# A change to a kernel

A Trainium2 kernel in raw Bass. Each change is traced through the code before it is run; then its result is given, and at the end why.

## The inputs

From the reference program:

~~~python
kernel_name = 'mk_conv_seq_d2_conv_nhwc256_r4_bc0e19'
~~~

The reference program's inputs, by name, type and shape:

~~~text
x: float32 [16, 56, 56, 64]
L0_conv_gamma: float32 [64]
L0_conv_beta: float32 [64]
L1_conv_n1_g: float32 [64]
L1_conv_n1_b: float32 [64]
L1_conv_n2_g: float32 [64]
L1_conv_n2_b: float32 [64]
L1_conv_w1: float32 [2, 8, 8, 8]
L1_conv_b1: float32 [2, 8, 8]
L1_conv_w2: float32 [2, 8, 8, 8]
L1_conv_b2: float32 [2, 8, 8]
L1_conv_mw1: float32 [64, 256]
L1_conv_mb1: float32 [256]
L1_conv_mw2: float32 [256, 64]
L1_conv_mb2: float32 [64]
~~~

## The kernel

This version passes the check below. Parts that the changes do not touch are left out, as marked.

~~~python
from contextlib import ExitStack
import numpy as np
import concourse.bass as bass
from concourse import mybir
F32 = mybir.dt.float32
F32R = mybir.dt.float32r
I32 = mybir.dt.int32
ALU = mybir.AluOpType
ACT = mybir.ActivationFunctionType
AX_X = mybir.AxisListType.X
B, H, W, C = 16, 56, 56, 64
N_TOK = B * H * W
NB = 8
BS = C // NB
HID = 4 * C
KF = H // 2 + 1
PAIRS = B // 2
ROWS = 2 * H
FREE = W * C
WP = W // 2
CH = C // 2
KR = 2 * KF
KHP = (KF + 1) // 2
SPEC = KF * KF
EPS_COV, EPS_LN, LAM = 1e-3, 1e-5, 0.01
HH = HID // 2
RSQRT_GUESS = 1597463007.0
SLICES = 7
SW = W // SLICES
S1, S2, L1, L2, INVW, FIN, B_CHUNKS = 0, 8, 16, 24, 32, 40, 48
A_CHUNKS = 14
BANK_X, BANK_M, BANK_HID = 0, 3, 4
def first(i):
    return i == 0
def last_pair(i):
    return i == PAIRS - 1
L1_DVE = (1, 3, 5, 7)
B_READERS = [("act",)] * B_CHUNKS
# ... lines 39 to 43 left out
def b_done(who, k):
    return sum(who in readers for readers in B_READERS[:k + 1])
B_ACT, B_DVE = (b_done(who, B_CHUNKS - 1) for who in ("act", "dve"))
X_BESIDE = {1: [[0], [], [1], []], 2: [[2], [], [3], []], 3: [[4], [5], [6], []]}
def x_bank(i, k):
    if i == 0:
        return 5 + k % 2
    return BANK_M if i == 1 and k % 2 == 1 else BANK_X
def before_in_bank(banks):
    last = {b: k for k, b in enumerate(banks)}
    out = []
    for k, b in enumerate(banks):
        out.append((last[b], k <= last[b] and b not in banks[:k]))
        last[b] = k
    return out
B_BANK = [(1, 2, 4, 5, 6, 7)[k % 6] if k < L2 else 1 + k % 2 for k in range(B_CHUNKS)]
FIRST_WHITEN = (0, 1, 2, 3, 4, 5, 6)
Y0_DVE = 40
WIDE = 4
ORDER = (4, 0, 1, 2, 3, 5, 6, 7)
WHITEN = (BANK_X,) * 5 + (1, 2)
B_BEFORE = before_in_bank(B_BANK)
def mlp_order(i):
    order = [("n2", 0), ("n2", 1)] if last_pair(i) else [("n2", 0)]
    for s in range(SLICES):
        order += [("hid", s, m, v) for m in range(2) for v in range(2)]
        if last_pair(i):
            order += [("out", s - 2)] * (s > 1) + [("mlp", s - 1)] * (s > 0) + [("n2", s + 2)] * (s < SLICES - 2)
        else:
            order += [("mlp", s - 1)] * (s > 0) + [("n2", s + 1)] * (s < SLICES - 1) + [("out", s - 1)] * (s > 0)
    if last_pair(i):
        return order + [("mlp", SLICES - 1), ("out", SLICES - 2), ("out", SLICES - 1)]
    return order + [("mlp", SLICES - 1), ("out", SLICES - 1)]
def mlp_bank(i, what):
    if what[0] == "hid":
        return BANK_HID + 2 * what[2] + what[3]
    if last_pair(i):
        return {"n2": BANK_X, "mlp": (BANK_M, 2)[what[1] % 2], "out": 1}[what[0]]
    return BANK_X if i == PAIRS - 2 and what == ("out", SLICES - 2) else BANK_M
class MlpChunks:
    def __init__(self, i):
        self.order = mlp_order(i)
        self.at = {what: k for k, what in enumerate(self.order)}
        self.bank = [mlp_bank(i, what) for what in self.order]
        self.before = before_in_bank(self.bank)
        self.act_done = {what: n + 1 for n, what in enumerate(what for what in self.order if what[0] != "out")}
CH_MLP = [MlpChunks(i) for i in range(PAIRS)]
C_CHUNKS = len(CH_MLP[0].order)
C_ACT, C_DVE = len(CH_MLP[0].act_done), SLICES
def out_done(s):
    return s + 1
CONST_COLS = {"ident": 128, "below": C, "minus": C, "f1": 2 * KR, "f2": 4 * KF, "invw": 112, "invh": 2 * ROWS,
              "mask1": 256, "mask2": 128}
PARAM_COLS = {"w1": 512, "w2": 256, "mw1": HID, "mw2": 2 * C, "beta": C, "g1": C, "b1": C, "mb2": 1,
              "fb2": 128, "gamma": 1, "g2": 1, "b2": 1, "fb1": 2, "mb1": 2, "g1c": 2, "b1c": 2}
def offsets(cols):
    at, out = 0, {}
    for name, n in cols.items():
        out[name] = (at, at + n)
        at += n
    return out, at
def build(nc, x, consts, params, out):
# ... lines 106 to 109 left out
    with ExitStack() as ctx:
        def sb(name, shape, dtype=F32):
            return ctx.enter_context(nc.sbuf_tensor(name, shape, dtype))
        def sem(name):
            return ctx.enter_context(nc.semaphore(name))
        cst = sb("cst", [128, c_n])
        prm = sb("prm", [128, p_n])
        def cc(name, rows=128):
            return cst[0:rows, c_at[name][0]:c_at[name][1]]
        def pp(name, rows=128):
            return prm[0:rows, p_at[name][0]:p_at[name][1]]
        ident = cc("ident")
        wy = sb("wy", [128, 128])
        w1s = sb("w1s", [128, 512])
# ... lines 124 to 128 left out
        CW = 130
# ... lines 130 to 147 left out
        psum = ctx.enter_context(nc.psum_tensor("psum", [128, 8, 512], F32))
        s_ident, s_cst, s_prm, s_x = sem("s_ident"), sem("s_cst"), sem("s_prm"), [sem(f"s_x{j}") for j in range(4)]
        s_ones, s_pilot, s_pilot_sb = sem("s_ones"), sem("s_pilot"), sem("s_pilot_sb")
# ... lines 151 to 153 left out
        s_dve, s_pe = sem("s_dve"), sem("s_pe")
# ... lines 155 to 178 left out
        DV_IDENT = 3
        DV_GRAM = DV_IDENT + 3
        DV_ROW = DV_GRAM + 1
        DV_NEG = DV_ROW + 2
        DV_COV = DV_NEG + 2
        DV_ELIM = DV_COV + 4 * (C - 1) - 1
        DV_DIAG = DV_ELIM + 3
        DV_W = DV_DIAG + 1 + 3 * 3 + 2
        DV_WY = DV_W + 2
# ... lines 188 to 199 left out
        stored = [sem("stored0"), sem("stored1")]
        bank = [psum[:, j, :] for j in range(8)]
        u_v = u_r[0:ROWS, :].rearrange("p (m j) -> p m j", j=CH)
        g_v = u_r[:, 0:FREE].rearrange("p (m h w j) -> p m h w j", m=2, h=2, w=W)
# ... lines 204 to 211 left out
        def quarter(q, cols):
            return slice(q * WP // 4 * cols, (q + 1) * WP // 4 * cols)
        def bc(ap2, n):
            return ap2.unsqueeze(2).broadcast_to((ROWS, n, C))
        def row(name, n):
            return pp(name, ROWS).unsqueeze(1).broadcast_to((ROWS, n, C))
        def half_h(k):
            return h_nat.rearrange("p (j w h) -> p j w h", j=CH, h=2)[:, :, k * WP:(k + 1) * WP, :]
        def row_h(name):
            return pp(name, ROWS).rearrange("p (j h) -> p j h", h=2).unsqueeze(2).broadcast_to((ROWS, CH, WP, 2))
        def layer_1_parts(k):
            part, half, b = k // 4, k // 2 % 2, k % 2
            a, z = L1_PARTS[part]
            t = bank[B_BANK[L1 + k]][:, 0:(z - a) * KF]
            return [(o_v[C * b:C * b + C, half, s, a:z, :], t[C * s:C * s + C, :].rearrange("p (k w) -> p k w", w=KF),
                     pp("fb1")[C * s:C * s + C, half:half + 1]) for s in range(2)]
        with nc.Block() as block:
# ... lines 229 to 247 left out
                def load(p):
                    src = x_v[ORDER[p]]
                    sp.dma_start(xin[:], src).then_inc(x_in, 16)
                def store(p, s):
                    sp.wait_ge(c_dve, p * C_DVE + out_done(s))
                    o = out_v[ORDER[p]]
                    sp.dma_start(o[:, s * SW * C:(s + 1) * SW * C], oslice[:, s % 2, :]).then_inc(stored[s % 2], 16)
# ... lines 255 to 281 left out
                def scale_and_bias(i):
                    h4 = h_nat.rearrange("p (j w h) -> p j w h", j=CH, h=2)
                    g, b = (pp(name, ROWS).rearrange("p (j h) -> p j h", h=2).unsqueeze(2).broadcast_to((ROWS, CH, W, 2))
                            for name in ("g1", "b1"))
                    pool.wait_ge(norm1_step, 4 * i + 4)
                    nc.gpsimd.tensor_tensor(h4, h4, g, ALU.mult).then_inc(h_scaled, 1)
                    pool.wait_ge(h_scaled, i)
                    nc.gpsimd.tensor_tensor(h4, h4, b, ALU.add).then_inc(h_ready, 1)
                def first_residual():
                    h4 = h_nat.rearrange("p (j w h) -> p j w h", j=CH, h=2)
                    y3, r3 = (t.rearrange("p (w c) -> p w c", c=C) for t in (ybuf[:], rf[0]))
                    pool.wait_ge(norm1_step, 4)
                    nc.gpsimd.tensor_tensor(r3, y3, row("b1", W), ALU.add).then_inc(r_begun, 1)
                    pool.wait_ge(pe_b, S2)
                    nc.gpsimd.tensor_tensor(h4, h4, pp("g1", ROWS).rearrange("p (j h) -> p j h", h=2).unsqueeze(2)
                                            .broadcast_to((ROWS, CH, W, 2)), ALU.mult).then_inc(h0_scaled, 1)
                    pool.wait_ge(r_begun, 1)
                    pool.wait_ge(h0_scaled, 1)
                    nc.gpsimd.tensor_tensor(r4[0], r4[0], h_tok, ALU.add).then_inc(r_ready, 1)
                def residual(i):
                    pool.wait_ge(h_ready, i)
                    for k in range(2):
                        ws = slice(k * WP, (k + 1) * WP)
                        if i > 1:
                            pool.wait_ge(c_dve, (i - 2) * C_DVE + out_done(3 + 3 * k))
                        nc.gpsimd.tensor_tensor(r4[i % 2][:, ws], h_tok[:, ws], y4[:, ws], ALU.add).then_inc(r_ready, 1)
                def shrunk_sum(i):
                    for c in range(8):
                        half, k = c // 4, c % 4
                        n = L2_KH[k] * C
                        pool.wait_ge(shrunk, i * 8 + c + 1)
                        yk = y_w[:, half, 8 * k:8 * k + L2_KH[k]]
                        a, b = (m[:, c % L2_BUFS, 0:n].rearrange("p (k b j) -> p k b j", b=2, j=CH) for m in (layer2, clamped))
                        nc.gpsimd.tensor_tensor(yk, a, b, ALU.subtract).then_inc(y_ready, 1)
# ... lines 316 to 326 left out
            def _(dve):
                def rsqrt_newton(r, v, t, link):
                    link(nc.vector.tensor_scalar(r.bitcast(I32), v.bitcast(I32), -0.5, RSQRT_GUESS, ALU.mult, ALU.add))
                    for _ in range(3):
                        link(nc.vector.tensor_tensor(t, r, r, ALU.mult))
                        link(nc.vector.scalar_tensor_tensor(t, v, -0.5, t, ALU.mult, ALU.mult))
                        link(nc.vector.scalar_tensor_tensor(r, t, 1.5, r, ALU.add, ALU.mult))
                def covariance_and_factor():
                    count = [0]
                    def link(ins, wait=True):
                        ins.then_inc(s_dve, 1)
                        count[0] += 1
                        if wait:
                            dve.wait_ge(s_dve, count[0])
# ... lines 341 to 344 left out
                    def centred(t, cols_out, cols_in):
                        n = (cols_in.stop - cols_in.start) // (2 * C)
                        return nc.vector.tensor_tensor(
                            cent[t % 2][:, cols_out].rearrange("p (w k) -> p w k", k=CW)[:, :, 1:1 + 2 * C].rearrange("p w (t c) -> p w t c", t=2),
                            xbuf[t % 4][:, cols_in].rearrange("p (w t c) -> p w t c", t=2, c=C),
                            pilot[0:ROWS, :].unsqueeze(1).unsqueeze(1).broadcast_to((ROWS, n, 2, C)),
                            ALU.subtract)
                    def centre(t):
                        dve.wait_ge(s_x[t % 4], 16 * (t // 4) + (0 if t % 4 == 0 else 16))
                        if t >= 2:
                            dve.wait_ge(s_gram, t - 1)
                        centred(t, slice(0, WP * CW), slice(0, FREE)).then_inc(s_cent, 1)
# ... lines 357 to 362 left out
                    dve.wait_ge(s_ident, 16)
                    link(nc.vector.tensor_copy(elim[:, 0, C:2 * C], ident[0:C, 0:C]), wait=False)
                    link(nc.vector.tensor_copy(elim[:, 1, C:2 * C], ident[0:C, 0:C]), wait=False)
                    link(nc.vector.tensor_scalar(eps_i[:], ident[0:C, 0:C], EPS_COV, None, ALU.mult))
                    assert count[0] == DV_IDENT
                    dve.wait_ge(s_gram, PAIRS - 2)
# ... lines 369 to 406 left out
                    for j in range(2):
                        link(nc.vector.tensor_tensor(ediag[:, j::2], elim[:, j, j:C:2], ident[0:C, j:C:2], ALU.mult))
                    link(nc.vector.reduce_sum(scol[:, 1:2], ediag[:], AX_X))
                    assert count[0] == DV_DIAG
# ... lines 411 to 422 left out
                def folded_weights():
                    dve.wait_ge(s_mlp_ps, 2)
                    nc.vector.tensor_tensor(hbias[:], hb_ps, pp("mb1"), ALU.add).then_inc(s_mlp, 1)
                    nc.vector.scalar_tensor_tensor(mw1s[:], mwm_ps, -float(ROWS) / C, mw1s[:], ALU.mult, ALU.add).then_inc(s_mlp, 1)
                def masked_weights():
                    dve.wait_ge(s_cst, 16)
                    for s in range(2):
                        for h in range(2):
                            cols = slice(256 * s + 128 * h, 256 * s + 128 * h + 128)
                            nc.vector.tensor_tensor(w1s[:, cols], pp("w1")[:, cols], cc("mask1")[:, 128 * s:128 * s + 128],
                                                    ALU.mult).then_inc(s_masked, 1)
                    for h in range(2):
                        nc.vector.tensor_tensor(w2s[:, 128 * h:128 * h + 128], pp("w2")[:, 128 * h:128 * h + 128], cc("mask2"),
                                                ALU.mult).then_inc(s_masked, 1)
                LN_LINKS = (17, 15)
                def stat_w(src, ws):
                    for w in ws:
                        last = nc.vector.bn_stats(stats[:, w, :], src[:, w * C:(w + 1) * C])
                    return last
# ... lines 442 to 444 left out
                    def link(ins):
                        ins.then_inc(ln_step[ln], 1)
                        count[0] += 1
                        return count[0]
                    def need(n):
                        dve.wait_ge(ln_step[ln], i * LN_LINKS[ln] + n + (LN_LINKS[ln] if half == 1 else 0))
# ... lines 451 to 466 left out
                def norm_count(i, n):
                    return i * 4 + n
                def half_w(t, k):
                    return t[:, k * WP * C:(k + 1) * WP * C].rearrange("p (w c) -> p w c", c=C)
                def multiply_rstd(i, k):
                    nc.vector.tensor_tensor(half_w(n2, k), half_w(rf[i % 2], k), bc(small[:, 8, k * WP:(k + 1) * WP], WP),
                                            ALU.mult).then_inc(n2_ready, 1)
                def ln1_stats(i, parts):
                    dve.wait_ge(whitened, (i + 1) * 7)
                    for q in parts:
                        last = stat_w(ybuf, range(7 * q, 7 * q + 7))
                        if q == 7:
                            last.then_inc(ln_step[0], 1)
                def ln1_subtract(i, k):
                    ws = slice(k * WP, (k + 1) * WP)
                    if i == 1 and k == 0:
                        dve.wait_ge(r_ready, 1)
                    nc.vector.tensor_tensor(h_tok[:, ws], ybuf[:].rearrange("p (w j h) -> p w j h", j=CH, h=2)[:, ws],
                                            small[:, 0, ws].unsqueeze(2).unsqueeze(2).broadcast_to((ROWS, WP, CH, 2)),
                                            ALU.subtract).then_inc(norm1_step, 1)
                def ln1_rstd(i, k):
                    dve.wait_ge(norm1_step, norm_count(i, 2 * k + 1))
                    nc.vector.tensor_tensor(half_h(k), half_h(k),
                                            small[:, 3, k * WP:(k + 1) * WP].unsqueeze(1).unsqueeze(3).broadcast_to((ROWS, CH, WP, 2)),
                                            ALU.mult).then_inc(norm1_step, 1)
                def ln2(i):
                    mean_rstd(i, 1)
                    if i < PAIRS - 2:
                        ev_whiten(i + 2, [0])
                    for k in range(2):
                        multiply_rstd(i, k)
                def ev_whiten(i, ks):
                    if i == 1:
                        dve.wait_ge(r_begun, 1)
                    else:
                        dve.wait_ge(r_ready, 2 * i - 1)
                    for k in ks:
                        dve.wait_ge(pe_a, i * A_CHUNKS + 7 + k + 1)
                        nc.vector.tensor_tensor(
                            ybuf[:, k * 512:(k + 1) * 512].rearrange("p (w c) -> p w c", c=C),
                            bank[WHITEN[k]][0:ROWS, :].rearrange("p (w c) -> p w c", c=C),
                            row("beta", 8), ALU.add).then_inc(whitened, 1)
                def ev_layer_1(i):
                    for k in L1_DVE:
                        dve.wait_ge(pe_b, i * B_CHUNKS + L1 + k + 1)
                        for dst, src, bias in layer_1_parts(k):
                            last = nc.vector.tensor_scalar(dst, src, bias, 0.0, ALU.add, ALU.max)
                        last.then_inc(b_dve, 1)
                def ev_layer_2(i, cs):
                    for c in cs:
                        half, k = c // 4, c % 4
                        dve.wait_ge(pe_b, i * B_CHUNKS + L2 + c + 1)
                        if c >= L2_BUFS or i > 0:
                            dve.wait_ge(y_ready, i * 8 + c - L2_BUFS + 1)
                        n = L2_KH[k] * C
                        nc.vector.tensor_tensor(
                            layer2[:, c % L2_BUFS, 0:n].rearrange("p (k m) -> p k m", m=C),
                            bank[B_BANK[L2 + c]][:, 0:n].rearrange("p (k m) -> p k m", m=C),
                            pp("fb2")[:, C * half:C * half + C].unsqueeze(1).broadcast_to((128, n // C, C)),
                            ALU.add).then_inc(b_dve, 1)
                        dve.wait_ge(b_dve, i * B_DVE + b_done("dve", L2 + c))
                        nc.vector.tensor_scalar(clamped[:, c % L2_BUFS, 0:n], layer2[:, c % L2_BUFS, 0:n], LAM, -LAM,
                                                ALU.min, ALU.max).then_inc(shrunk, 1)
                def ev_mlp(i, s):
                    k = CH_MLP[i].at["out", s]
                    dve.wait_ge(pe_c, i * C_CHUNKS + k + 1)
                    uses = 4 if s % 2 == 0 else 3
                    if s >= 2 or i > 0:
                        dve.wait_ge(stored[s % 2], 16 * (i * uses + s // 2))
                    nc.vector.tensor_tensor(
                        oslice[:, s % 2, :].rearrange("p (w h j) -> p w h j", h=2, j=CH),
                        bank[CH_MLP[i].bank[k]][0:ROWS, :].rearrange("p (w h j) -> p w h j", h=2, j=CH),
                        rf[i % 2][:, s * SW * C:(s + 1) * SW * C].rearrange("p (w j h) -> p w h j", h=2, j=CH),
                        ALU.add).then_inc(c_dve, 1)
                def ev_inv_h(i, ks):
                    for k in ks:
                        if k == 0:
                            dve.wait_ge(r_ready, 2 * i + 1)
                        dve.wait_ge(pe_b, i * B_CHUNKS + FIN + k + 1)
                        q, h, c2 = k // 4, k // 2 % 2, k % 2
                        r = rf[i % 2].rearrange("p (w d j h) -> p w d j h", j=CH // 2, d=2, h=2)[:, q * WP:(q + 1) * WP, c2, :, h]
                        nc.vector.tensor_tensor(r, bank[B_BANK[FIN + k]][0:ROWS, 0:7 * C].rearrange("p (w j) -> p w j", w=WP),
                                                r, ALU.add).then_inc(b_dve, 1)
                def ln2_stats(i, k):
                    dve.wait_ge(b_dve, i * B_DVE + b_done("dve", FIN + 4 * (k // 4) + 3))
                    last = stat_w(rf[i % 2], range(7 * k, 7 * k + 7))
                    if k == 7 or k == 3 and last_pair(i):
                        last.then_inc(ln_step[1], 1)
                def step(i, ahead, behind):
                    def slice_(s, e0, e1, e2, e3):
                        e0()
                        e1()
                        e2()
                        if behind and s > 0:
                            ev_mlp(i - 1, s - 1)
                        e3()
                    def next_(what, *args):
                        if ahead:
                            what(i + 1, *args)
                    if behind:
                        ln2_stats(i - 1, 4)
                        if i > 1:
                            ev_mlp(i - 2, SLICES - 1)
                        for k in range(5, 8):
                            ln2_stats(i - 1, k)
                        ln2(i - 1)
                    next_(ev_whiten, [1] if behind else [0, 1])
                    ev_layer_1(i)
                    if i == 0:
                        folded_weights()
                    slice_(0, lambda: next_(ev_whiten, [2, 3, 4]), lambda: next_(ev_whiten, [5]),
                           lambda: next_(ev_whiten, [6]), lambda: next_(ln1_stats, [0]))
                    slice_(1, lambda: ev_layer_2(i, [0]), lambda: (ev_layer_2(i, [1]), next_(ln1_stats, [1])),
                           lambda: ev_layer_2(i, [2]), lambda: (ev_layer_2(i, [3]), next_(ln1_stats, [2])))
                    slice_(2, lambda: (ev_layer_2(i, [4]), next_(ln1_stats, [3])),
                           lambda: (ev_layer_2(i, [5]), next_(ln1_stats, [4])),
                           lambda: ev_layer_2(i, [6]), lambda: (ev_layer_2(i, [7]), next_(ln1_stats, [5])))
                    slice_(3, lambda: next_(ln1_stats, [6, 7]), lambda: next_(mean_rstd, 0),
                           lambda: next_(ln1_subtract, 0), lambda: None)
                    slice_(4, lambda: next_(ln1_rstd, 0), lambda: next_(ln1_subtract, 1), lambda: None,
                           lambda: next_(ln1_rstd, 1))
                    slice_(5, lambda: ev_inv_h(i, [0, 1]), lambda: None, lambda: ev_inv_h(i, [2, 3]), lambda: None)
                    if ahead:
                        slice_(6, lambda: ev_inv_h(i, [4, 5]), lambda: (ln2_stats(i, 0), ln2_stats(i, 1)),
                               lambda: ev_inv_h(i, [6, 7]), lambda: (ln2_stats(i, 2), ln2_stats(i, 3)))
                def last_mlp(i):
                    for k in range(4):
                        ln2_stats(i, k)
                    ev_inv_h(i, [4, 5])
                    mean_rstd(i, 1, 0)
                    multiply_rstd(i, 0)
                    ev_mlp(i - 1, SLICES - 2)
                    ev_inv_h(i, [6, 7])
                    ev_mlp(i - 1, SLICES - 1)
                    for k in range(4, 8):
                        ln2_stats(i, k)
                    mean_rstd(i, 1, 1)
                    multiply_rstd(i, 1)
                    for s in range(SLICES):
                        ev_mlp(i, s)
                def first_h():
                    for k in range(7):
                        dve.wait_ge(whitened, k + 1)
                        last = stat_w(ybuf, range(8 * k, 8 * k + 8))
                    last.then_inc(ln_step[0], 1)
                    mean_rstd(0, 0)
                    late, early = slice(Y0_DVE, W), slice(0, Y0_DVE)
                    nc.vector.scalar_tensor_tensor(small[:, 4, late], small[:, 0, late], -1.0, small[:, 3, late],
                                                   ALU.mult, ALU.mult).then_inc(h0_shift, 1)
                    y4 = ybuf[:].rearrange("p (w j h) -> p w j h", j=CH, h=2)
                    mean, rstd = (small[:, j, early].unsqueeze(2).unsqueeze(2).broadcast_to((ROWS, Y0_DVE, CH, 2)) for j in (0, 3))
                    nc.vector.tensor_tensor(h_tok[:, early], y4[:, early], mean, ALU.subtract).then_inc(h0_sub, 1)
                    dve.wait_ge(h0_sub, 1)
                    nc.vector.tensor_tensor(h_tok[:, early], h_tok[:, early], rstd, ALU.mult).then_inc(norm1_step, 2)
                    masked_weights()
                covariance_and_factor()
                first_h()
                step(0, True, False)
                for i in range(1, PAIRS - 1):
                    step(i, True, True)
                step(PAIRS - 1, False, True)
                last_mlp(PAIRS - 1)
            @block.tensor
            def _(pe):
                def covariance():
                    pe.wait_ge(s_ones, 1)
                    pe.wait_ge(s_first[0], 16)
                    nc.tensor.matmul(pil, pilot_w[:], xin[:, 0:C], start=True, stop=True).then_inc(s_pilot, 1)
                    def gram_tile(t):
                        for w in range(WP):
                            if t in (0, PAIRS - 1) and w % 7 == 0 and w < 21:
                                pe.wait_ge(s_cent_part, w // 7 + (1 if t == 0 else 4))
                            if w == (21 if t in (0, PAIRS - 1) else 0):
                                pe.wait_ge(s_cent, t + 1)
                            pair = cent[t % 2][:, w * CW:w * CW + CW]
                            if t < WIDE:
                                last = nc.tensor.matmul(gram, pair[:, 1:1 + 2 * C], pair, start=(t == 0 and w == 0), stop=False,
                                                        skip_group_check=True)
                                continue
                            for v in range(2):
                                cols = slice(v * (C + 1), (v + 1) * (C + 1))
                                last = nc.tensor.matmul(gram[C * v:C * v + C, cols], pair[:, 1 + C * v:1 + C * v + C], pair[:, cols],
                                                        start=False, stop=False, skip_group_check=True)
                        last.then_inc(s_gram, 1)
                    for t in range(PAIRS):
                        gram_tile(t)
                        if t == 0:
                            pe.wait_ge(s_beta, 16)
                            pe.wait_ge(s_ones, MEMSETS)
                            for k in range(5):
                                beta_rows(k)
                        if 4 <= t < PAIRS - 1:
                            transpose_x(0, ((0, 1, 2), (3, 4), (5, 6))[t - 4])
                    pe.wait_ge(s_ident, 16)
                    pe.wait_ge(a_act, 7)
                    pe.wait_ge(s_dve, DV_GRAM - 1)
                    nc.tensor.matmul(row_ps, gtmp[:, C:C + 1], ident[0:C, 0:C], start=True, stop=True).then_inc(s_pe, 1)
                    pe.wait_ge(s_dve, DV_ROW)
                    nc.tensor.matmul(outer_ps, rowd[:, 0:C], rowd[:, 0:C], start=True, stop=True).then_inc(s_pe, 1)
                def mean_column():
                    pe.wait_ge(s_dve, DV_COV)
                    nc.tensor.matmul(mcol_ps, rowd[:, 2 * C:4 * C], ident[0:1, 0:1], start=True, stop=True).then_inc(s_negm, 1)
                def beta_rows(k):
                    nc.tensor.matmul(bank[FIRST_WHITEN[k]][0:ROWS, :], one_row[:],
                                     beta_row[:].unsqueeze(1).broadcast_to((1, 8, C)), start=True, stop=False,
                                     skip_group_check=True)
                def folded_weights():
                    pe.wait_ge(s_mw1, 1)
                    pe.wait_ge(a_act, 2 * 7)
                    for m in range(2):
                        last = nc.tensor.matmul(hb_ps[:, m:m + 1], pp("mw1", C)[:, HH * m:HH * m + HH], pp("b2", C),
                                                start=True, stop=True)
                    last.then_inc(s_mlp_ps, 1)
                    nc.tensor.matmul(mwm_ps, pilot_w[0:C, :], mw1s[0:C, :], start=True, stop=True).then_inc(s_mlp_ps, 1)
                def keep_streaming(k):
                    for part in ((0, C), (C, 0), (C, C)):
                        rows, cols = (slice(at, at + C) for at in part)
                        t = bank[7] if part[0] else bank[5 + k % 2]
                        nc.tensor.matmul(t[cols, 128:128 + 128], ident[rows, 0:C], ident[rows, 0:128], start=True, stop=True,
                                         skip_group_check=True)
                def factor():
                    for k in range(C - 1):
                        j = max(k - 1, 0)
                        rows = elim[:, j % 2, k:k + C + 1]
                        pe.wait_ge(s_dve, DV_COV + 4 * j)
                        one = nc.tensor.matmul(rowk_ps[k % 2], ident[0:C, k:k + 1].broadcast_to((C, C)), rows,
                                               start=True, stop=(k == 0))
                        if k > 2:
                            keep_streaming(k)
                        if k > 0:
                            pe.wait_ge(s_dve, DV_COV + 4 * j + 2)
                            one = nc.tensor.matmul(rowk_ps[k % 2], ahead_v[:, j % 2:j % 2 + 1].broadcast_to((C, C)),
                                                   rows, start=False, stop=True)
                        one.then_inc(s_pe, 1)
                        if k == 0:
                            mean_column()
                        if k == 2:
                            pe.wait_ge(s_negm, 2)
                        if 2 < k < C - 2:
                            keep_streaming(k)
                    pe.wait_ge(s_dve, DV_ELIM)
                    for k in (5, 6):
                        beta_rows(k)
                    pe.wait_ge(s_negm, 2)
                    pe.wait_ge(s_dve, DV_W)
                    nc.tensor.transpose(wt_ps, ediag[:], ident[0:C, 0:C]).then_inc(s_pe, 1)
                def free_b(i, k):
                    j, earlier = B_BEFORE[k]
                    if earlier:
                        if B_BANK[k] >= BANK_HID and i > 1:
                            pe.wait_ge(c_act, (i - 2) * C_ACT + CH_MLP[i - 2].act_done["hid", SLICES - 1, 1, 1])
                        if i == 0:
                            return bank[B_BANK[k]]
                        i = i - 1
                    if "act" in B_READERS[j]:
                        pe.wait_ge(b_act, i * B_ACT + b_done("act", j))
                    if "dve" in B_READERS[j]:
                        pe.wait_ge(b_dve, i * B_DVE + b_done("dve", j))
                    return bank[B_BANK[k]]
                def free_c(i, what):
                    mine = CH_MLP[i]
                    j, earlier = mine.before[mine.at[what]]
                    if not earlier:
                        if mine.order[j][0] == "out":
                            pe.wait_ge(c_dve, i * C_DVE + out_done(mine.order[j][1]))
                        else:
                            pe.wait_ge(c_act, i * C_ACT + mine.act_done[mine.order[j]])
                    elif what[0] == "hid" and last_pair(i):
                        pe.wait_ge(c_act, (i - 1) * C_ACT + CH_MLP[i - 1].act_done["hid", SLICES - 1, what[2], what[3]])
                    elif what[0] == "n2" and last_pair(i):
                        pe.wait_ge(c_dve, (i - 1) * C_DVE + out_done(SLICES - 2))
                    elif i > 0:
                        pe.wait_ge(c_act, i * C_ACT)
                        pe.wait_ge(c_dve, i * C_DVE)
                        if last_pair(i):
                            pe.wait_ge(b_dve, PAIRS * B_DVE)
                    return bank[mine.bank[mine.at[what]]]
                def transpose_x(i, ks):
                    if 0 in ks:
                        pe.wait_ge(*((x_in, 16 * i) if i > 0 else (s_x[0], 16)))
                    for k in ks:
                        if i == 0:
                            if k == 1:
                                pe.wait_ge(s_pilot_sb, 1)
                            if k > 1:
                                pe.wait_ge(a_act, k - 1)
                        elif i == 1:
                            pe.wait_ge(*((whitened, 1 + 3 * k) if k < 2 else (a_act, 7 + k - 1)))
                        elif k > 0:
                            pe.wait_ge(a_act, i * 7 + k)
                        elif i > 1:
                            pe.wait_ge(whitened, (i - 1) * 7 + 5)
                        t = bank[x_bank(i, k)]
                        for j in range(4):
                            w = 4 * k + j
                            last = nc.tensor.transpose(t[:, j * ROWS:(j + 1) * ROWS], xin[:, w * 128:w * 128 + 128],
                                                       ident[0:ROWS, 0:ROWS])
                        last.then_inc(pe_a, 1)
                def whiten(i, ks):
                    pe.wait_ge(*((a_act, i * 7 + 7) if i > 0 else (x0_ready, 1)))
                    for k in ks:
                        if i > 0 and 0 < k < 5:
                            pe.wait_ge(whitened, i * 7 + k)
                        t = bank[(WHITEN if i > 0 else FIRST_WHITEN)[k]]
                        for j in range(4):
                            w = 4 * k + j
                            last = nc.tensor.matmul(t[0:ROWS, j * 128:(j + 1) * 128], xT[:, w * ROWS:(w + 1) * ROWS],
                                                    wy[:], start=(i > 0), stop=True, skip_group_check=(i == 0))
                        last.then_inc(pe_a, 1)
                def dft_h(i):
                    if i == 0:
                        pe.wait_ge(norm1_step, 4)
                    else:
                        pe.wait_ge(h_ready, i)
                    for k in range(8):
                        if i > 1 and k == 2:
                            mlp_out(i - 2, SLICES - 1)
                        if i > 1 and k == 4:
                            turn_out(i - 2, SLICES - 1)
                        t = free_b(i, S1 + k)
                        for j in range(4):
                            last = nc.tensor.matmul(t[0:ROWS, j * 2 * KR:(j + 1) * 2 * KR], h_w[:, 4 * k + j, :],
                                                    cc("f1", ROWS), start=True, stop=True)
                        last.then_inc(pe_b, 1)
                def dft_w(i):
                    pe.wait_ge(b_act, i * B_ACT + b_done("act", S2 - 1))
                    for k in range(8):
                        t = free_b(i, S2 + k)
                        for j in range(min(4, KF - 4 * k)):
                            last = nc.tensor.matmul(t[:, j * 4 * KF:(j + 1) * 4 * KF], u_r[0:ROWS, (4 * k + j) * 128:(4 * k + j + 1) * 128],
                                                    cc("f2", ROWS), start=True, stop=True)
                        last.then_inc(pe_b, 1)
                def layer_1(i):
                    if i == 0:
                        pe.wait_ge(s_masked, 6)
                    for k in range(0, 8, 2):
                        part, half = k // 4, k // 2 % 2
                        pe.wait_ge(b_act, i * B_ACT + b_done("act", S2 + 3 if part == 0 else L1 - 1))
                        a, z = L1_PARTS[part]
                        t = [free_b(i, L1 + k + b) for b in range(2)]
                        for s in range(2):
                            for b in range(2):
                                one = nc.tensor.matmul(t[b][:, 0:(z - a) * KF],
                                                       w1s[C * b:C * b + C, 256 * s + 128 * half:256 * s + 128 * half + 128],
                                                       p_v[C * b:C * b + C, s, half, a:z, :].rearrange("p k w -> p (k w)"),
                                                       start=(s == 0), stop=(s == 1))
                                if s == 1:
                                    one.then_inc(pe_b, 1)
                def layer_2(i, c):
                    half, k = c // 4, c % 4
                    if c < 2 and i < PAIRS - 1:
                        pe.wait_ge(whitened, (i + 1) * 7 + 6 + c)
                    t = free_b(i, L2 + c)
                    for j in range(L2_KH[k]):
                        at = (half * KF + 8 * k + j) * KR
                        for r in range(2):
                            last = nc.tensor.matmul(t[C * r:C * r + C, j * C:j * C + C], o_g[:, at:at + C],
                                                    w2s[:, 128 * half + C * r:128 * half + C * r + C],
                                                    start=True, stop=True)
                    last.then_inc(pe_b, 1)
                def inv_w(i, ks):
                    for k in ks:
                        pe.wait_ge(y_ready, i * 8 + 4 * (k // 4) + 4)
                        t = free_b(i, INVW + k)
                        for j in range(4):
                            last = nc.tensor.matmul(t[:, j * 112:j * 112 + 112], y_v[:, 4 * k + j, :], cc("invw"),
                                                    start=True, stop=True)
                        last.then_inc(pe_b, 1)
                def inv_h(i, k):
                    q, h = k // 2, k % 2
                    pe.wait_ge(b_act, i * B_ACT + b_done("act", INVW + 4 * h + 3))
                    t = [free_b(i, FIN + 2 * k + d) for d in range(2)]
                    for m in range(2):
                        g = g_v[:, m, h, q * WP:(q + 1) * WP, :].rearrange("p w j -> p (w j)")
                        for d in range(2):
                            rows = slice(C * d, C * d + KR)
                            one = nc.tensor.matmul(t[d][0:ROWS, 0:7 * C], cc("invh")[rows, ROWS * m:ROWS * m + ROWS], g[rows],
                                                   start=(m == 0), stop=(m == 1))
                            if m == 1:
                                one.then_inc(pe_b, 1)
                def transpose_n(i, s):
                    if s == 0:
                        pe.wait_ge(n2_ready, 2 * i + 1)
                    if s == 3:
                        pe.wait_ge(n2_ready, 2 * i + 2)
                    t = free_c(i, ("n2", s))
                    for j in range(4):
                        w = 4 * s + j
                        last = nc.tensor.transpose(t[:, j * ROWS:(j + 1) * ROWS], n2[:, w * 128:w * 128 + 128],
                                                   ident[0:ROWS, 0:ROWS])
                    last.then_inc(pe_c, 1)
                def mlp_in(i, s):
                    pe.wait_ge(c_act, i * C_ACT + CH_MLP[i].act_done["n2", s])
                    for m, v in ((0, 0), (0, 1), (1, 0), (1, 1)):
                        t = free_c(i, ("hid", s, m, v))
                        nc.tensor.matmul(t[:, 0:4 * ROWS], mw1s[C * v:C * v + C, HH * m:HH * m + HH],
                                         n2T[C * v:C * v + C, s % 2, :], start=True, stop=True).then_inc(pe_c, 1)
                def mlp_out(i, s):
                    t = free_c(i, ("mlp", s))
                    pe.wait_ge(c_act, i * C_ACT + CH_MLP[i].act_done["hid", s, 1, 1])
                    for m in range(2):
                        for v in range(2):
                            last = nc.tensor.matmul(t[C * v:C * v + C, 0:4 * ROWS], pp("mw2")[:, C * m:C * m + C],
                                                    hid[:, s % 2, m, v, :], start=(m == 0), stop=(m == 1))
                    last.then_inc(pe_c, 1)
                def turn_out(i, s):
                    t = free_c(i, ("out", s))
                    pe.wait_ge(c_act, i * C_ACT + CH_MLP[i].act_done["mlp", s])
                    for w in range(SW // 2):
                        last = nc.tensor.transpose(t[0:ROWS, w * 128:w * 128 + 128],
                                                   mlp_t[:, w * ROWS:(w + 1) * ROWS], ident)
                    last.then_inc(pe_c, 1)
                def mlp(i, s, fill):
                    mlp_in(i, s)
                    if s > 0:
                        mlp_out(i, s - 1)
                    fill(0)
                    fill(1)
                    if s < SLICES - 1:
                        transpose_n(i, s + 1)
                    fill(2)
                    if s > 0:
                        turn_out(i, s - 1)
                    fill(3)
                def step(i, ahead, ahead2, behind):
                    def slice_(s, fill):
                        if behind:
                            mlp(i - 1, s, fill)
                        else:
                            for j in range(4):
                                fill(j)
                    def whiten_next(j):
                        if ahead and j < 3:
                            whiten(i + 1, [4 + j])
                    def and_x(s, what):
                        def both(j):
                            what(j)
                            if ahead2:
                                transpose_x(i + 2, X_BESIDE[s][j])
                        return both
                    dft_h(i)
                    if ahead:
                        whiten(i + 1, [0])
                    dft_w(i)
                    if ahead:
                        whiten(i + 1, [1])
                    layer_1(i)
# ... lines 914 to 976 left out
            def _(act):
                def ev_x(i, ks):
                    for k in ks:
                        act.wait_ge(pe_a, i * A_CHUNKS + k + 1)
                        nc.scalar.activation(xT[:, k * 4 * ROWS:(k + 1) * 4 * ROWS], bank[x_bank(i, k)][:, 0:4 * ROWS],
                                             ACT.Identity, bias=negm[:]).then_inc(a_act, 1)
                def ev_dft_h(i):
                    for k in range(8):
                        if i > 1 and k == 2:
                            ev_mlp_t(i - 2, SLICES - 1)
                        act.wait_ge(pe_b, i * B_CHUNKS + S1 + k + 1)
                        nc.scalar.copy(u_v[:, :, 4 * k:4 * k + 4],
                                       bank[B_BANK[S1 + k]][0:ROWS, 0:8 * KR].rearrange("p (j m) -> p m j", j=4)
                                       ).then_inc(b_act, 1)
                def scaled_dft_w(k, n):
                    t = bank[B_BANK[S2 + k]][:, 0:n * 4 * KF].rearrange("p (k s h w) -> p s h k w", s=2, h=2, w=KF)
                    for h in range(2):
                        last = nc.scalar.activation(p_v[:, :, h, 4 * k:4 * k + n, :], t[:, :, h], ACT.Identity,
# ... lines 995 to 1003 left out
                def ev_dft_w(i):
                    for k in range(8):
                        act.wait_ge(pe_b, i * B_CHUNKS + S2 + k + 1)
                        n = min(4, KF - 4 * k)
                        if i == 0:
                            scaled_dft_w(k, n)
                            continue
                        t = bank[B_BANK[S2 + k]][:, 0:n * 4 * KF].rearrange("p (k m w) -> p m k w", m=4, w=KF)
                        nc.scalar.copy(p_v[:, :, :, 4 * k:4 * k + n, :].rearrange("p s h k w -> p (s h) k w"), t).then_inc(b_act, 1)
                def ev_layer_1(i):
                    for k in range(8):
                        if k not in L1_DVE:
                            act.wait_ge(pe_b, i * B_CHUNKS + L1 + k + 1)
                            for dst, src, bias in layer_1_parts(k):
                                last = nc.scalar.activation(dst, src, ACT.Relu, bias=bias)
                            last.then_inc(b_act, 1)
                def ev_inv_w(i, ks):
                    for k in ks:
                        act.wait_ge(pe_b, i * B_CHUNKS + INVW + k + 1)
                        nc.scalar.copy(g_v[:, :, k // 4, :, 4 * (k % 4):4 * (k % 4) + 4],
                                       bank[B_BANK[INVW + k]][:, 0:448].rearrange("p (j w m) -> p m w j", j=4, m=2)).then_inc(b_act, 1)
                def ev_n2(i, s):
                    k = CH_MLP[i].at["n2", s]
                    act.wait_ge(pe_c, i * C_CHUNKS + k + 1)
                    if s > 1:
                        act.wait_ge(pe_c, i * C_CHUNKS + CH_MLP[i].at["hid", s - 2, 1, 1] + 1)
                    nc.scalar.copy(n2T[:, s % 2, :], bank[CH_MLP[i].bank[k]][:, 0:4 * ROWS]).then_inc(c_act, 1)
                def gelu(i, s, m):
                    for v in range(2):
                        k = CH_MLP[i].at["hid", s, m, v]
                        act.wait_ge(pe_c, i * C_CHUNKS + k + 1)
                        nc.scalar.activation(hid[:, s % 2, m, v, :], bank[CH_MLP[i].bank[k]][:, 0:4 * ROWS], ACT.Gelu,
                                             bias=hbias[:, m:m + 1]).then_inc(c_act, 1)
                def ev_mlp_t(i, s):
                    k = CH_MLP[i].at["mlp", s]
                    act.wait_ge(pe_c, i * C_CHUNKS + k + 1)
                    if s > 0:
                        act.wait_ge(pe_c, i * C_CHUNKS + CH_MLP[i].at["out", s - 1] + 1)
                    nc.scalar.activation(mlp_t[:], bank[CH_MLP[i].bank[k]][:, 0:4 * ROWS], ACT.Identity,
                                         bias=pp("mb2")).then_inc(c_act, 1)
                def last_mlp(i):
                    ev_mlp_t(i - 1, SLICES - 1)
                    ev_n2(i, 0)
                    ev_n2(i, 1)
                    for s in range(SLICES):
                        gelu(i, s, 0)
                        gelu(i, s, 1)
                        if s > 0:
                            ev_mlp_t(i, s - 1)
                        if s < SLICES - 2:
                            ev_n2(i, s + 2)
                    ev_mlp_t(i, SLICES - 1)
                def mlp(i, s, fill):
                    gelu(i, s, 0)
                    gelu(i, s, 1)
                    if s > 0:
                        ev_mlp_t(i, s - 1)
                    fill(0)
                    fill(1)
                    if s < SLICES - 1:
                        ev_n2(i, s + 1)
                    fill(2)
                    fill(3)
                def step(i, ahead2, behind):
                    def slice_(s, fill):
                        if behind:
                            mlp(i - 1, s, fill)
                        else:
                            for j in range(4):
                                fill(j)
                    def x_next(s, j):
                        if ahead2:
                            ev_x(i + 2, X_BESIDE[s][j])
                    def first_inv_w(j):
                        ev_inv_w(i, [j])
                        x_next(3, j)
# ... lines 1080 to 1091 left out
                for k in range(7):
                    act.wait_ge(pe_a, k + 1)
                    nc.scalar.copy(xT[:, k * 4 * ROWS:(k + 1) * 4 * ROWS], bank[x_bank(0, k)][:, 0:4 * ROWS]).then_inc(a_act, 1)
                act.wait_ge(s_negm, 1)
                nc.scalar.copy(negm[:], mcol_ps).then_inc(s_negm, 1)
# ... lines 1097 to 1104 left out
                for k in range(7):
                    act.wait_ge(pe_a, 7 + k + 1)
                    nc.scalar.copy(ybuf[:, k * 512:(k + 1) * 512], bank[FIRST_WHITEN[k]][0:ROWS, :]).then_inc(whitened, 1)
                ev_x(1, range(7))
                act.wait_ge(h0_shift, 1)
# ... lines 1110 to 1123 left out
MEMSETS = 8
L1_PARTS = [(0, 15), (15, KF)]
L2_OUT = [CH // 2 * (q % 2) + q // 2 for q in range(CH)]
def constants():
    at, n = offsets(CONST_COLS)
    c = np.zeros((128, n), np.float32)
    def put(name, m):
        c[:m.shape[0], at[name][0]:at[name][1]] = m.reshape(m.shape[0], -1)
# ... lines 1132 to 1175 left out
    put("minus", -np.eye(C))
    put("ident", np.eye(128))
    return c
def layout(i):
    at, n = offsets(PARAM_COLS)
    p = np.zeros((128, n), np.float32)
    def put(name, m):
        p[:m.shape[0], at[name][0]:at[name][1]] = m.reshape(m.shape[0], -1)
    def rows(v):
        return np.broadcast_to(v.reshape(1, -1), (128, v.size))
    def mix(v):
        return v.reshape(2, CH, -1).transpose(1, 0, 2).reshape(v.shape)
    G = CH // BS
# ... lines 1189 to 1203 left out
    put("mw1", np.tile(mix(i["L1_conv_mw1"]), (2, 1)))
# ... lines 1205 to 1208 left out
    put("mb2", np.tile(i["L1_conv_mb2"], 2).reshape(128, 1))
# ... lines 1210 to 1219 left out
    put("g2", np.tile(mix(i["L1_conv_n2_g"]), 2).reshape(128, 1))
    put("b2", np.tile(mix(i["L1_conv_n2_b"]), 2).reshape(128, 1))
# ... lines 1222 to 1225 left out
def kernel(**inputs):
    import numpy as _np
    import concourse.bacc as _bacc
    from concourse.bass_utils import run_bass_kernel_spmd as _run
    i = {k: _np.asarray(v) for k, v in inputs.items()}
    arrays = {"x_dram": _np.ascontiguousarray(i["x"]), "consts_dram": constants(), "params_dram": layout(i)}
    nc = _bacc.Bacc("TRN2", target_bir_lowering=False, num_devices=1)
    aps = {k: nc.dram_tensor(k, v.shape, F32, kind="ExternalInput").ap() for k, v in arrays.items()}
    out = nc.dram_tensor("out_dram", (B, H, W, C), F32, kind="ExternalOutput").ap()
    build(nc, aps["x_dram"], aps["consts_dram"], aps["params_dram"], out)
    r = _run(nc, [arrays], core_ids=[0])
    return r.results[0]["out_dram"]
~~~

## The check

Each version is built for the chip and then run in the instruction-level simulator with its race detector on. The run must end, and the outputs must be finite and agree with the reference within bounds. A version can fail by a data race, a semaphore race, a deadlock, NaN or inf, wrong values, a read of memory that it has not written, or a refusal by the build. The simulator fills memory that was never written with NaN and refuses most reads of bytes that still belong to an earlier tile. The race detector takes semaphore waits and drains, with what follows from them, as order. Queue order serves between TensorE's matmuls and transposes, except in the row-tile case below; on another engine it does not order a compute instruction's write after an earlier compute instruction's read, whatever the distance. It also counts as data races, when nothing orders them, two engines on one PSUM bank and 32-partition quadrant, reads included; two matmuls from different row tiles of one tiling mode into one bank and quadrant; and two Pool instructions in which different Q7 cores both read or both write the same 16 partitions, the cores being counted from each operand's start partition. A wait on an engine's compute instruction covers its earlier compute instructions. Most reads of SBUF or PSUM bytes last written under another tensor's name are refused, padding included.

## Change 1, to the kernel above

~~~diff
--- before.py
+++ after.py
@@ -684,6 +684,9 @@
                         t = bank[7] if part[0] else bank[5 + k % 2]
                         nc.tensor.matmul(t[cols, 128:128 + 128], ident[rows, 0:C], ident[rows, 0:128], start=True, stop=True,
                                          skip_group_check=True)
+                def stream_full(n):
+                    for _ in range(n):
+                        nc.tensor.matmul(bank[7][:, 128:256], ident, ident, start=True, stop=True, skip_group_check=True)
                 def factor():
                     for k in range(C - 1):
                         j = max(k - 1, 0)
@@ -704,12 +707,15 @@
                             pe.wait_ge(s_negm, 2)
                         if 2 < k < C - 2:
                             keep_streaming(k)
+                    stream_full(3)
                     pe.wait_ge(s_dve, DV_ELIM)
                     for k in (5, 6):
                         beta_rows(k)
+                        stream_full(2)
                     pe.wait_ge(s_negm, 2)
                     pe.wait_ge(s_dve, DV_W)
                     nc.tensor.transpose(wt_ps, ediag[:], ident[0:C, 0:C]).then_inc(s_pe, 1)
+                    stream_full(3)
                 def free_b(i, k):
                     j, earlier = B_BEFORE[k]
                     if earlier:
~~~

### Trace

1. Hunk 1 adds `stream_full(n)`: n matmuls `ident` × `ident` into `bank[7][:, 128:256]`, all 128 partitions, start and stop true, with no semaphore. Hunk 2 calls it four times in `factor()`. There are 3 matmuls before `pe.wait_ge(s_dve, DV_ELIM)`, 2 after each of `beta_rows(5)` and `beta_rows(6)`, and 3 after the `wt_ps` transpose. Touched: PSUM bank 7, quadrants 0 to 3, bytes 512 to 1023 of the bank. No count or wait changes.

2. Operands: `ident = cc("ident")` is a [128,128] fp32 SBUF view, so K=128, M=128, N=128. The output is 128 fp32 columns inside one 2 KiB bank. `turn_out` already uses the whole `ident` as a TensorE operand. Its bytes come with `s_ident`, and PE executed `pe.wait_ge(s_ident, 16)` in `covariance()`. `keep_streaming` already reads both row halves. The operand is legal and written.

3. Row tiles: does a full-array matmul clash with `keep_streaming`? That helper places row half 64:128 in bank 7 and row half 0:64 in `bank[5 + k % 2]`, partitions 64:128. The new matmul uses 128 rows, another tiling mode, so it is not a pair of row tiles of one mode. The check's row-tile clause does not apply; queue order covers these TensorE writes.

4. First call, after k = C-2 = 62. Is DVE reading bank 7 then? The last `keep_streaming` runs at k=62, from `if k > 2`, into bank 7 quadrants 0 to 3 while DVE works through the elimination steps. For k=3, a middle k=30 and k=62 bank 7 is written beside that DVE work. `mcol_ps`, read by ACT, was settled by `pe.wait_ge(s_negm, 2)` at k=2. The location of `rowk_ps` is left out, but existing writes already cover bank 7 in this phase. No new conflict shows here.

5. Second and third calls: `beta_rows(5)` and `(6)` write banks 5 and 6, and the new matmuls write bank 7. `first_mm` clears written-bits of bank 7 only, so the open beta groups in banks 0 to 6 keep theirs. The gram accumulation is already over. Values survive.

6. Fourth call: where does `wt_ps` lie? Its definition is left out, so the printed lines must decide. `beta_rows(k)` for k=0..4 ran during gram tile t=0 and filled `bank[FIRST_WHITEN[k]][0:ROWS, :]`, namely banks 0 to 4, partitions 0 to 111, all 512 columns. k=5,6 fill banks 5 and 6 just before the transpose. Then `whiten(0, ...)` uses `start=(i > 0)`, which is false, and adds onto those rows over all columns. ACT copies the full [0:ROWS, 512] of each into `ybuf`.

7. Could `wt_ps` share a bank in 0 to 6? The transpose yields a 64×64 block, on 64 partitions; partitions 112 to 127 cannot hold it, and columns are all taken. A block there would overwrite beta rows and make the passing kernel wrong. The one `psum` tensor is [128, 8, 512], and the Trainium skill gives PSUM 8 banks of 2 KiB per partition, so it fills the memory. `wt_ps` therefore lies in bank 7.

8. Who reads `wt_ps`? The reader's lines are in the omitted part, but `.then_inc(s_pe, 1)` on the transpose signals a consumer, and `DV_WY = DV_W + 2` gives two DVE links that follow towards `wy`. GpSimd and DMA have no PSUM access, so the reader is DVE or ACT, working in bank 7 on at least two quadrants.

9. Is that read ordered against the last three matmuls? PE issues the transpose, then `stream_full(3)` with no wait between. The consumer is released by the transpose's increment, exactly when the streaming writes start. No increment follows that tells it the streaming is over, and PE does not wait for the read. Column separation does not help: the Trainium skill's PSUM page says two engines on one bank and quadrant collide even at disjoint columns.

10. Deadlock and semaphore counts: the new matmuls neither wait nor increment, so `s_pe`, `s_dve` and `s_negm` keep their totals. Those paths stay closed.

11. Weighing: the first three calls find no new reader, and the operands are sound. The fourth writes bank 7 while the transposed factor is being read from bank 7, unordered on every schedule. The forecast is a PSUM bank conflict reported as a data race.

Verdict before the run: it fails with a data race (chance of passing: 5 in 100).

### Result

The version failed with a data race.

~~~text
PsumBankConflict: PSUM bank conflict (core 0): DVE READ(psum) and the earlier PE WRITE(psum) both use PSUM bank 7, partitions 0-31, and nothing orders them: the earlier instruction is PE instruction #868 and engine DVE is only synchronized with PE instructions through #865.
Prior Instruction I-4414 :  PE Matmult out=[dt.float32@psum_set+3712:[[4096, 128], [1, 128]]] in=[dt.float32@cst_set:[[1208, 128], [1, 128]], dt.float32@cst_set:[[1208, 128], [1, 128]]] start_tensor_calc=True stop_tensor_calc=True tile_size=(128, 128) tile_position=(0, 0) 
Current Instruction I-945 : DVE TensorCopy wait:S[s_ones]>=8 out=[dt.float32@wy_set:[[128, 64], [1, 2], [2, 32]]] in=[dt.float32@psum_set+3584:[[4096, 64], [1, 64]]]  update:S[s_dve]++1
~~~

## Trying a fix

Step 9 found it: PE #868 is the last matmul of the fourth `stream_full(3)`, while DVE I-945, synchronized through #865, copies `wt_ps` from bank 7, partitions 0-63. The trailing stream needs quadrants that this copy leaves alone; partitions 64-127 keep its place after the transpose.

~~~diff
--- before.py
+++ after.py
@@ -685,7 +685,7 @@
                         nc.tensor.matmul(t[cols, 128:128 + 128], ident[rows, 0:C], ident[rows, 0:128], start=True, stop=True,
                                          skip_group_check=True)
-                def stream_full(n):
+                def stream_full(n, at=0):
                     for _ in range(n):
-                        nc.tensor.matmul(bank[7][:, 128:256], ident, ident, start=True, stop=True, skip_group_check=True)
+                        nc.tensor.matmul(bank[7][at:128, 128:256], ident[:, at:128], ident, start=True, stop=True, skip_group_check=True)
                 def factor():
                     for k in range(C - 1):
@@ -716,5 +716,5 @@
                     pe.wait_ge(s_dve, DV_W)
                     nc.tensor.transpose(wt_ps, ediag[:], ident[0:C, 0:C]).then_inc(s_pe, 1)
-                    stream_full(3)
+                    stream_full(3, C)
                 def free_b(i, k):
                     j, earlier = B_BEFORE[k]
~~~

The three late matmuls write quadrants 2 and 3, and the DVE copy reads 0 and 1, so no bank and quadrant is shared. K=128 with M=64 is a form `layer_2` already uses at partition 64. No count or wait moves. The risk is a left-out reader of bank 7's upper partitions beside the stream, or a second fault hidden in the earlier calls; the link after I-945 likely reads the same `wt_ps`. Passing is likely. Chance of passing: 88 in 100.

The patched version passed the check.

The run confirms that the race is gone and that no other was reported, with the first three calls still on all 128 partitions; the patched version was not run on a chip. The patch cures the fault and adds no wait. It gives up half the stationary columns in the last three matmuls. The try rests on left-out lines for any other reader of bank 7; only the run shows that none conflicts, and it does not show what the link after I-945 reads.

## Why change 1 failed

The deciding rule comes from the check and the PSUM skill page: two engines on one bank and 32-partition quadrant conflict when nothing orders their accesses. Before the change nothing stood directly behind the `wt_ps` transpose in `factor()` to write beside the released read.

A chip would be harmed if the accesses overlap in time: the page measures `PSUM_COLLISION`, status 1004 and wrong read data for a TensorE write beside a VectorE read. That was not run here.

The trace in hindsight. The trace's forecast was right, by the right cause. Step 9 decided it, resting on steps 6 to 8, which deduced the unprinted place of `wt_ps` by excluding banks 0 to 6. The message confirms bank 7 (3584 = 7 × 512) and settles step 8's "DVE or ACT" as DVE, with 64 partitions, hence two quadrants. The counts of steps 1, 4 and 6 hold: bytes 512 to 1023, last k = 62, `ROWS` = 112. Step 6 is loose on timing: `beta_rows(k)` for k=0..4 is issued after `gram_tile(0)`, in the `t == 0` pass of the loop, not during that tile; nothing rests on it.

Step 4 rested on left-out lines, the place of `rowk_ps`. The patched version leaves the first call on all 128 partitions and passes, so the check found no conflict there.

To carry over. When filler matmuls are added behind a signalled PSUM write, check which engine that signal releases and whether its read shares a bank and quadrant with the fillers while nothing orders the two; separate columns do not help.
